# A change to a kernel

A Trainium2 kernel in raw Bass. Each change is traced through the code before it is run; then its result is given, and at the end why.

## The inputs

From the reference program:

~~~python
kernel_name = 'mk_decoder_postln_d1_seqx_r8_b4d205'
~~~

The reference program's inputs, by name, type and shape:

~~~text
x: float32 [32, 64, 128]
ctx_1024: float32 [32, 64, 128]
L0_attn_Wqkv: float32 [384, 128]
L0_attn_Wout: float32 [128, 128]
L0_xattn_Wq: float32 [128, 128]
L0_xattn_bq: float32 [128]
L0_xattn_Wk: float32 [128, 128]
L0_xattn_bk: float32 [128]
L0_xattn_Wv: float32 [128, 128]
L0_xattn_bv: float32 [128]
L0_xattn_Wo: float32 [128, 128]
L0_xattn_bo: float32 [128]
L0_ffn_Wr: float32 [128, 8]
L0_ffn_W1: float32 [8, 128, 512]
L0_ffn_b1: float32 [8, 512]
L0_ffn_W2: float32 [8, 512, 128]
L0_ffn_b2: float32 [8, 128]
~~~

## The kernel

This version passes the check below. Parts that the changes do not touch are left out, as marked.

~~~python
from contextlib import ExitStack
import concourse.bass as bass
from concourse import mybir
import numpy as np
F32 = mybir.dt.float32
ALU = mybir.AluOpType
ACT = mybir.ActivationFunctionType
AX = mybir.AxisListType
P = 128
BATCH, SEQ, D = 32, 64, 128
PAIRS = BATCH // 2
HEADS, DH = 16, 8
SCALE = 1.0 / float(np.sqrt(DH))
SOFTMAX_EPS = 1e-6
CLIP_FLOOR = float(np.exp(-50.0))
LN_EPS = 1e-5
E = 8
FF = 512
FJ = FF // P
TOPK = 2
CAP = int(SEQ / E * 1.25)
PSLOT = 2 * CAP
ESLOT = PAIRS * PSLOT
DSLOT = E * PSLOT
BSLOT = E * CAP
A, B = 0, 1
def need(eng, sem, count):
    if isinstance(count, int) and count <= 0:
        return
    eng.wait_ge(sem, count)
def capped(n):
    return min(n, PAIRS) if isinstance(n, int) else n
def peeled(eng, count, body, first=1):
    for m in range(first):
        body(m)
    with eng.Fori(first, count) as m:
        body(m)
# ... lines 38 to 45 stand in the diff
        run(i)
    for i in range(PAIRS, PAIRS + 3):
        run(i)
def decoder_kernel(nc, t_in, out):
    with ExitStack() as ctx:
        def sb(name, shape):
            return ctx.enter_context(nc.sbuf_tensor(name, shape, F32))
        def sem(name):
            return ctx.enter_context(nc.semaphore(name))
        def sem2(name):
            return [sem(name + "_self"), sem(name + "_cross")]
        xT = sb("xT", [P, PAIRS * P])
        cT = sb("cT", [P, PAIRS * P])
        xnat = sb("xnat", [P, PAIRS, D])
        x1b_all = sb("x1b_all", [P, PAIRS, D])
        x2_all = sb("x2_all", [P, PAIRS, D])
        logits = sb("logits", [P, PAIRS, E])
        ident = sb("ident", [P, P])
        hmask = sb("hmask", [P, 4, SEQ])
        before = sb("before", [P, P])
        rank = sb("rank", [P, E])
        slotno = sb("slotno", [P, PSLOT])
# ... lines 68 to 75 stand in the diff
        bv_cols = sb("bv_cols", [P, P])
        bo_all = sb("bo_all", [P, D])
        wr = sb("wr", [P, E])
        b1 = sb("b1", [P, E, FJ])
        b2 = sb("b2", [P, E])
        mhalf = sb("mhalf", [P, 1])
        xs = [sb(f"xs{n}", [P, 2, 2, SEQ]) for n in (A, B)]
# ... lines 83 to 96 stand in the diff
        VE = [sb(f"VE{n}", [P, 1]) for n in (A, B)]
        RS = [sb(f"RS{n}", [P, 1]) for n in (A, B)]
        XN = [sb(f"XN{n}", [P, D]) for n in (A, B)]
        x2T = sb("x2T", [P, P])
        rmax = sb("rmax", [P, PAIRS])
# ... lines 102 to 110 left out
        x2s = [sb(f"x2s{n}", [P, D]) for n in range(2)]
# ... lines 112 to 114 left out
        w2 = [sb(f"w2_{n}", [P, FJ, D]) for n in range(2)]
        HT = [sb(f"HT{n}", [P, FJ, ESLOT]) for n in range(2)]
        yg_in = [sb(f"yg_in{n}", [P, 4, BSLOT]) for n in range(2)]
        yg = [sb(f"yg{n}", [P, 4, P]) for n in range(2)]
        res = [sb(f"res{n}", [P, D]) for n in range(2)]
        bank = [ctx.enter_context(nc.psum_tensor(f"bank{n}", [P, 512], F32)) for n in range(8)]
        S_bank = [bank[0], bank[1]]
        PT_bank = [bank[2], bank[3]]
        QV_bank = bank[4]
        K_bank = bank[5]
        O_bank = bank[6]
# ... lines 126 to 140 stand in the diff
        ye_done = [sem("ye_done0"), sem("ye_done1")]
        h_done, h_ready_act, h_ready_dve = sem("h_done"), sem("h_ready_act"), sem("h_ready_dve")
        y_ready = [sem("yexp_ready0"), sem("yexp_ready1")]
        x2s_ready = [sem("x2s_ready0"), sem("x2s_ready1")]
        d_done = [sem("d_done0"), sem("d_done1")]
        buf_ready = [sem("buf_ready0"), sem("buf_ready1")]
        ygin_ready = [sem("ygin_ready0"), sem("ygin_ready1")]
        ygt_done = [sem("ygt_done0"), sem("ygt_done1")]
        yg_ready = [sem("yg_ready0"), sem("yg_ready1")]
        c_done = [sem("c_done0"), sem("c_done1")]
        fr_ready, fst, fmv = [sem("fr0"), sem("fr1")], [sem("fst0"), sem("fst1")], [sem("fmv0"), sem("fmv1")]
        fve, frs, res_ready = [sem("fve0"), sem("fve1")], [sem("frs0"), sem("frs1")], [sem("res0"), sem("res1")]
        router, rz_ready, rexp_ready = sem("router"), sem("rz_ready"), sem("rexp_ready")
        chosen_ready, pos_done, disp_ready, gdisp_ready = sem("chosen_ready"), sem("pos_done"), sem("disp_ready"), sem("gdisp_ready")
# ... lines 155 to 161 stand in the diff
            def load(dst, name, s, view=None):
                src = t_in[name] if view is None else view
                sp.dma_start(dst, src).then_inc(s, 16)
                return 1
            half = PAIRS * P // 8
            n = load(xT[:, 0:half], "xT", first_in, t_in["xT"][:, 0:half])
            n += load(wq[A][:], "wq_self", first_in) + load(wk[A][:], "wk_self", first_in)
# ... lines 169 to 179 stand in the diff
            def weights(e, k):
                sp.dma_start(w1[k][:], t_in["w1"][bass.ds(e, 1)].rearrange("o c f -> c (o f)")).then_inc(w_in[k], 16)
                sp.dma_start(w2[k][:], t_in["w2"][bass.ds(e, 1)].rearrange("o (j p) c -> p (o j) c", p=P)).then_inc(w_in[k], 16)
            weights(0, 0)
# ... lines 184 to 188 left out
            with sp.Fori(0, PAIRS // 2) as m:
                for k in range(2):
                    sp.wait_ge(res_ready[k], m + 1)
                    sp.dma_start(out[bass.ds(2 * m + k, 1)].rearrange("o t c -> t (o c)"), res[k][:]).then_inc(out_done, 16)
            sp.wait_ge(out_done, 16 * PAIRS)
        @block.gpsimd
        def _(pool):
            for n in (A, B):
                nc.gpsimd.memset(QZ[n][:], 0.0)
                nc.gpsimd.memset(VB[n][:], 0.0)
# ... lines 199 to 210 stand in the diff
                need(pool, k_done[n], u)
                src = xt_view[n][:, bass.ds(u, 1)].rearrange("p o b k -> p (o b) k")
                nc.gpsimd.tensor_copy(xs[n][:], src.unsqueeze(2).broadcast_to([P, 2, 2, SEQ])).then_inc(xs_ready[n], 1)
# ... lines 214 to 235 stand in the diff
                nc.gpsimd.tensor_copy(x2s[k][:], x2_all[:, bass.ds(p, 1)].rearrange("p o c -> p (o c)"))\
                    .then_inc(x2s_ready[k], 1)
            for k in range(2):
                copy_x2(k, k)
# ... lines 240 to 248 left out
            def copy_yg(p, k):
                d = yg_in[k][:].rearrange("p n (e s) -> p n e s", s=CAP)
                for b in range(2):
                    nc.gpsimd.tensor_copy(d[:, b], yv[:, bass.ds(p, 1), b].rearrange("p o e s -> p (o e) s"))
                    last = nc.gpsimd.tensor_copy(d[:, 2 + b], gv[:, bass.ds(p, 1), b].rearrange("p o e s -> p (o e) s"))
                last.then_inc(ygin_ready[k], 1)
# ... lines 255 to 267 left out
        def _(act):
            def spread_queries(n, u):
                need(act, qv_done[n], u + 1)
                need(act, s_done[n], 2 * u)
                for g in range(4):
                    r = slice(32 * g, 32 * g + 32)
                    src = QV_bank[r, 0:P].rearrange("p (b q) -> p b q", b=2)
                    if n == A:
                        last = nc.scalar.activation(QZ[n][r, :, g], src, ACT.Copy)
                    else:
                        last = nc.scalar.activation(QZ[n][r, :, g], src, ACT.Identity, bias=bias[r, 0:1])
# ... lines 279 to 303 stand in the diff
                    need(act, qv_done[B], u)
                    nc.scalar.activation(x1T[:].rearrange("p b q -> p (b q)"), Y_bank[:, P:2 * P], ACT.Copy)\
                        .then_inc(xt_ready[n], 1)
                else:
                    need(act, lg_done, u)
                    nc.scalar.activation(x2T[:], Y_bank[:, P:2 * P], ACT.Copy).then_inc(xt_ready[n], 1)
            def keep_logits(u):
                need(act, lg_done, u + 1)
                nc.scalar.activation(logits[:, bass.ds(u, 1)].rearrange("p o e -> p (o e)"), Y_bank[:, 2 * P:2 * P + E],
# ... lines 313 to 343 stand in the diff
            bufv = buf[:].rearrange("p e (u s) -> p u e s", s=PSLOT)
            with act.Fori(0, PAIRS // 2) as m:
                act.wait_ge(d_done[0], m + 1)
                nc.scalar.activation(bufv[:, bass.ds(2 * m, 1)].rearrange("p o e s -> p (o e) s"),
                                     bank[0][:, 0:DSLOT].rearrange("p (e s) -> p e s", s=PSLOT), ACT.Copy).then_inc(buf_ready[0], 1)
            def hidden(e, k, j, m):
                act.wait_ge(h_done, FJ * e + j + 1)
                if not isinstance(m, int) or m > 0:
                    act.wait_ge(ye_done[k], m)
                nc.scalar.activation(HT[k][:, j], bank[j][:, 0:ESLOT], ACT.Relu,
                                     bias=b1[:, bass.ds(e, 1), j]).then_inc(h_ready_act, 1)
            def experts(m):
                for k in range(2):
# ... lines 357 to 362 left out
                    nc.scalar.activation(yexp[:, bass.ds(2 * m, 1)].rearrange("p o s -> p (o s)"), bank[4][:, 0:ESLOT],
                                         ACT.Identity, bias=b2[:, bass.ds(2 * m, 1)]).then_inc(y_ready[0], 1)
# ... lines 365 to 367 left out
            def keep_turned(m):
                for k in range(2):
                    act.wait_ge(ygt_done[k], m + 1)
                    need(act, c_done[k], m)
                    nc.scalar.activation(yg[k][0:BSLOT].rearrange("p n c -> p (n c)"), bank[k][0:BSLOT, :], ACT.Copy)\
                        .then_inc(yg_ready[k], 1)
            peeled(act, PAIRS // 2, keep_turned)
        @block.tensor
        def _(pe):
# ... lines 377 to 405 stand in the diff
                need(pe, km_ready[n], u + 1)
                need(pe, z_ready[n], 2 * u + b)
                for gp in range(2):
                    last = mm(S_bank[n][:, 256 * gp:256 * gp + 256], QZ[n][:, b, 2 * gp:2 * gp + 2], KM[n][:, b],
# ... lines 410 to 416 stand in the diff
                last.then_inc(t_done[n], 1)
# ... lines 418 to 525 stand in the diff
            pe.wait_ge(bo_ready, 1)
            pipeline(pe, iteration)
            pe.wait_ge(chosen_ready, 1)
            mm(bank[6][:, 0:PAIRS * E], before[:], chosen[:].rearrange("p u e -> p (u e)"), start=True, stop=True)\
                .then_inc(pos_done, 1)
            pe.wait_ge(disp_ready, 1)
            def dispatch(m):
                for k in range(2):
                    need(pe, x2s_ready[k], m + 1)
                    need(pe, buf_ready[k], m)
                    mm(bank[k][:, 0:DSLOT], x2s[k][:], disp[:, bass.ds(2 * m + k, 1)].rearrange("p o e s -> p (o e s)"),
# ... lines 537 to 547 left out
            def down(e, k, m):
# ... lines 549 to 552 left out
                for j in range(FJ):
                    last = mm(bank[4 + k][:, 0:ESLOT], w2[k][:, j], HT[k][:, j], start=(j == 0), stop=(j == FJ - 1))
                last.then_inc(ye_done[k], 1)
# ... lines 556 to 567 left out
            def turn_pair(k, m):
# ... lines 569 to 571 left out
                for n in range(4):
                    last = nc.tensor.transpose(bank[k][0:BSLOT, P * n:P * n + P], yg_in[k][:, n], ident[:])
                last.then_inc(ygt_done[k], 1)
            def combine(k, m):
                pe.wait_ge(yg_ready[k], m + 1)
                need(pe, fr_ready[k], m)
                for b in range(2):
                    last = mm(bank[6 + k][:, 0:D], yg[k][0:BSLOT, 2 + b], yg[k][0:BSLOT, b], start=(b == 0), stop=(b == 1))
                last.then_inc(c_done[k], 1)
# ... lines 581 to 592 left out
        def _(dve):
            V = nc.vector
            def mask_keys(n, u):
                need(dve, k_done[n], u + 1)
                need(dve, s_done[n], 2 * u)
                src = K_bank[:, 0:P].rearrange("p (b k) -> p b k", b=2)
                if n == A:
                    V.tensor_tensor(KM[n][:], src.unsqueeze(2).broadcast_to([P, 2, 4, SEQ]), headed(hmask[:], 2), ALU.mult)\
                        .then_inc(km_ready[n], 1)
                else:
                    for b in range(2):
                        last = V.scalar_tensor_tensor(KM[n][:, b], headed(src[:, b], 4), bias[:, 1:2], hmask[:],
                                                      ALU.add, ALU.mult)
                    last.then_inc(km_ready[n], 1)
            def row_max(n, u, b):
                need(dve, s_done[n], 2 * u + b + 1)
                V.tensor_reduce(MX[n][:, b], S_bank[n][:].rearrange("p (h k) -> p h k", k=SEQ), AX.X, ALU.max)\
                    .then_inc(mx_ready[n], 1)
            def less_max(n, u, b):
                need(dve, mx_ready[n], 2 * u + b + 1)
# ... lines 613 to 639 stand in the diff
                    x = xnat[:, bass.ds(u, 1)]
                else:
                    need(dve, x1b_ready, u + 1)
                    x = x1b_all[:, bass.ds(u, 1)]
                V.tensor_tensor(R[n][:], Y_bank[:, 0:D], x.rearrange("p o c -> p (o c)"), ALU.add).then_inc(r_ready[n], 1)
                need(dve, r_ready[n], u + 1)
                V.bn_stats(ST[n][:], R[n][:]).then_inc(st_ready[n], 1)
                dve.wait_ge(rest_in, 16 * REST)
                need(dve, st_ready[n], u + 1)
                V.bn_aggr(MV[n][:], ST[n][:]).then_inc(mv_ready[n], 1)
                need(dve, mv_ready[n], u + 1)
                V.tensor_scalar(VE[n][:], MV[n][:, 1:2], LN_EPS, None, ALU.add).then_inc(ve_ready[n], 1)
            def layer_norm(n, u):
                need(dve, rs_ready[n], u + 1)
                need(dve, xt_done[n], u)
                need(dve, x1b_ready if n == A else x2_kept, u)
                V.tensor_scalar(XN[n][:], R[n][:], MV[n][:, 0:1], RS[n][:], ALU.subtract, ALU.mult)\
                    .then_inc(xn_ready[n], 1)
# ... lines 658 to 696 stand in the diff
                count[0] += 1
                ins.then_inc(router, 1)
                dve.wait_ge(router, count[0])
            wide = lambda t: t[:].unsqueeze(2).broadcast_to([P, PAIRS, E])
            dve.wait_ge(lg_ready, PAIRS)
            then(V.tensor_reduce(rmax[:], logits[:], AX.X, ALU.max))
            V.tensor_tensor(rz[:], logits[:], wide(rmax), ALU.subtract).then_inc(rz_ready, 1)
            dve.wait_ge(rexp_ready, 1)
            then(V.tensor_reduce(rmax[:], prob[:], AX.X, ALU.add))
            then(V.reciprocal(rmax[:], rmax[:]))
            then(V.tensor_tensor(prob[:], prob[:], wide(rmax), ALU.mult))
            left = prob
            for k in range(TOPK):
                then(V.tensor_reduce(rmax[:], left[:], AX.X, ALU.max))
                then(V.tensor_tensor(cand[:], left[:], wide(rmax), ALU.is_equal))
                then(V.tensor_tensor(cand[:], cand[:], headed(rank[:], PAIRS), ALU.mult))
# ... lines 713 to 718 left out
            V.tensor_tensor(chosen[:], pick[0][:], pick[1][:], ALU.add).then_inc(chosen_ready, 1)
# ... lines 720 to 724 left out
            V.tensor_tensor(disp[:].rearrange("p u e s -> p (u e) s"), headed(slotno[:], PAIRS * E),
                            flat(place).unsqueeze(2).broadcast_to([P, PAIRS * E, PSLOT]), ALU.is_equal).then_inc(disp_ready, 1)
# ... lines 727 to 732 left out
            V.tensor_tensor(gdisp[:].rearrange("p u e s -> p (u e) s"), disp[:].rearrange("p u e s -> p (u e) s"),
                            flat(gate).unsqueeze(2).broadcast_to([P, PAIRS * E, PSLOT]), ALU.mult).then_inc(gdisp_ready, 1)
# ... lines 735 to 745 left out
            def odd_result(m):
                dve.wait_ge(ye_done[1], m + 1)
                V.tensor_scalar(yexp[:, bass.ds(2 * m + 1, 1)].rearrange("p o s -> p (o s)"), bank[5][:, 0:ESLOT],
                                b2[:, bass.ds(2 * m + 1, 1)], None, ALU.add).then_inc(y_ready[1], 1)
# ... lines 750 to 753 left out
            def sum_stats(k, m):
                dve.wait_ge(c_done[k], m + 1)
                need(dve, res_ready[k], m)
                V.tensor_tensor(R[k][:], bank[6 + k][:, 0:D], x2_all[:, bass.ds(2 * m + k, 1)].rearrange("p o c -> p (o c)"),
                                ALU.add).then_inc(fr_ready[k], 1)
                dve.wait_ge(fr_ready[k], m + 1)
                V.bn_stats(ST[k][:], R[k][:]).then_inc(fst[k], 1)
                dve.wait_ge(rest_in, 16 * REST)
                dve.wait_ge(fst[k], m + 1)
                V.bn_aggr(MV[k][:], ST[k][:]).then_inc(fmv[k], 1)
                dve.wait_ge(fmv[k], m + 1)
                V.tensor_scalar(VE[k][:], MV[k][:, 1:2], LN_EPS, None, ALU.add).then_inc(fve[k], 1)
            def finish(m):
                for k in range(2):
                    sum_stats(k, m)
                for k in range(2):
                    dve.wait_ge(frs[k], m + 1)
                    need(dve, out_done, 32 * m)
                    V.tensor_scalar(res[k][:], R[k][:], MV[k][:, 0:1], RS[k][:], ALU.subtract, ALU.mult)\
                        .then_inc(res_ready[k], 1)
            peeled(dve, PAIRS // 2, finish)
FIRST = 6
REST = 17
def kernel(x, ctx_1024, L0_attn_Wqkv, L0_attn_Wout, L0_xattn_Wq, L0_xattn_bq, L0_xattn_Wk, L0_xattn_bk, L0_xattn_Wv,
           L0_xattn_bv, L0_xattn_Wo, L0_xattn_bo, L0_ffn_Wr, L0_ffn_W1, L0_ffn_b1, L0_ffn_W2, L0_ffn_b2):
# ... lines 779 to 787 stand in the diff
    tok, batch = row % SEQ, row // SEQ
    hh = (row // DH) % 4
    f = np.float32
    slot = np.where(batch[:, None, None] == np.arange(2)[None, :, None], np.arange(CAP)[None, None, :], -2)
    arrays = {
        "xT": c(x.reshape(PAIRS * P, D).T),
# ... lines 794 to 803 stand in the diff
        "w1": c(np.asarray(L0_ffn_W1)), "w2": c(np.asarray(L0_ffn_W2)),
        "b1": c(np.asarray(L0_ffn_b1).reshape(E, FJ, P).transpose(2, 0, 1)),
# ... lines 806 to 811 stand in the diff
    }
    nc = bacc.Bacc("TRN2", target_bir_lowering=False, num_devices=1)
    t_in = {k: nc.dram_tensor(f"in_{k}", v.shape, F32, kind="ExternalInput").ap() for k, v in arrays.items()}
    out = nc.dram_tensor("out", (PAIRS, P, D), F32, kind="ExternalOutput").ap()
    decoder_kernel(nc, t_in, out)
    r = run_bass_kernel_spmd(nc, [{f"in_{k}": v for k, v in arrays.items()}], core_ids=[0])
    return r.results[0]["out"].reshape(BATCH, SEQ, D)
~~~

## The check

Each version is built for the chip and then run in the instruction-level simulator with its race detector on. The run must end, and the outputs must be finite and agree with the reference within bounds. A version can fail by a data race, a semaphore race, a deadlock, NaN or inf, wrong values, a read of memory that it has not written, or a refusal by the build. The simulator fills memory that was never written with NaN and refuses most reads of bytes that still belong to an earlier tile.

## Change 1, to the kernel above

~~~diff
--- before.py
+++ after.py
@@ -38,8 +38,7 @@
 def pipeline(eng, iteration):
     def run(i):
         live = lambda u: not isinstance(u, int) or 0 <= u < PAIRS
-        units = (i, i - 2, i - 1, i - 3)
-        iteration(*[u if live(u) else None for u in units])
+        iteration(*[u if live(u) else None for u in (i, i - 1, i - 2, i - 3)])
     for i in range(4):
         run(i)
     with eng.Fori(4, PAIRS) as i:
@@ -68,8 +67,8 @@
         wq = [sb("wq_self", [P, D]), sb("wq_cross", [P, D])]
         wk = [sb("wk_self", [P, D]), sb("wk_cross", [P, D])]
         wv = [sb("wv_self", [P, D]), sb("wv_cross", [P, D])]
-        wo = [sb("wo_self", [P, 2, D]), sb("wo_cross", [P, 2, D])]
-        wo_full = sb("wo_full", [P, D])
+        wo = [sb("wo_self", [P, D]), sb("wo_cross", [P, D])]
+        ones_sel = sb("ones_sel", [P, 2, 32])
         bias = sb("bias", [P, 4])
         bo_row = sb("bo_row", [1, D])
         ones_row = sb("ones_row", [1, P])
@@ -83,14 +82,13 @@
         x1T = sb("x1T", [P, 2, SEQ])
         QZ = [sb(f"QZ{n}", [P, 2, 4, SEQ]) for n in (A, B)]
         KM = [sb(f"KM{n}", [P, 2, 4, SEQ]) for n in (A, B)]
-        VB = [sb(f"VB{n}", [P, 2, 2, 2, 2, 18]) for n in (A, B)]
+        VB = [sb(f"VB{n}", [P, 8, 96]) for n in (A, B)]
         MX = [sb(f"MX{n}", [P, 2, 8]) for n in (A, B)]
         PZ = [sb(f"PZ{n}", [P, 2, 8, SEQ]) for n in (A, B)]
         PT = [sb(f"PT{n}", [P, 2, 4, P]) for n in (A, B)]
-        DEN = [sb(f"DEN{n}", [P, 8, 2]) for n in (A, B)]
-        REC = [sb(f"REC{n}", [P, 8, 2]) for n in (A, B)]
-        ON = [sb(f"ON{n}", [P, 8, 2, 8]) for n in (A, B)]
-        OT = [sb(f"OT{n}", [P, 2, SEQ]) for n in (A, B)]
+        DEN = sb("DEN", [P, P])
+        REC = [sb(f"REC{n}", [P, P]) for n in (A, B)]
+        ON = [sb(f"ON{n}", [P, P]) for n in (A, B)]
         R = [sb(f"R{n}", [P, D]) for n in (A, B)]
         ST = [sb(f"ST{n}", [P, 6]) for n in (A, B)]
         MV = [sb(f"MV{n}", [P, 2]) for n in (A, B)]
@@ -126,15 +124,15 @@
         Y_bank = bank[7]
         first_in, rest_in, out_done = sem("first_in"), sem("rest_in"), sem("out_done")
         w_in = [sem("w_in0"), sem("w_in1")]
-        zero_ready, ones_ready, bv_ready = sem("zero_ready"), sem("ones_ready"), sem("bv_ready")
+        zero_ready, bv_ready = sem("zero_ready"), sem("bv_ready")
         bo_sum, bo_ready = sem("bo_sum"), sem("bo_ready")
         xs_ready = sem2("xs_ready")
         qv_done, k_done = sem2("qv_done"), sem2("k_done")
         qz_ready, vb_ready, km_ready = sem2("qz_ready"), sem2("vb_ready"), sem2("km_ready")
         s_done, mx_ready, z_ready, p_ready = sem2("s_done"), sem2("mx_ready"), sem2("z_ready"), sem2("p_ready")
+        clip_go, clip_ready = [sem("clip_go0"), sem("clip_go1")], sem("clip_ready")
         t_done, pt_ready, pv_done = sem2("t_done"), sem2("pt_ready"), sem2("pv_done")
-        den_ready, rec_ready, on_ready = sem2("den_ready"), sem2("rec_ready"), sem2("on_ready")
-        ot_done, ot_ready, y_done = sem2("ot_done"), sem2("ot_ready"), sem2("y_done")
+        den_ready, rec_ready, on_ready, y_done = sem("den_ready"), sem2("rec_ready"), sem2("on_ready"), sem2("y_done")
         r_ready, st_ready, mv_ready, ve_ready = sem2("r_ready"), sem2("st_ready"), sem2("mv_ready"), sem2("ve_ready")
         rs_ready, xn_ready, xt_done, xt_ready = sem2("rs_ready"), sem2("xn_ready"), sem2("xt_done"), sem2("xt_ready")
         x1b_ready, x2_kept, lg_done, lg_ready = sem("x1b_ready"), sem("x2_kept"), sem("lg_done"), sem("lg_ready")
@@ -155,7 +153,6 @@
         def headed(ap, n):
             return ap.unsqueeze(1).broadcast_to([ap.shape[0], n, *ap.shape[1:]])
         xt_view = [t[:, :].rearrange("p (u b k) -> p u b k", b=2, k=SEQ) for t in (xT, cT)]
-        O_view = O_bank[:, 0:288].rearrange("p (n g h d) -> p n g h d", n=8, g=2, h=2)
         block = ctx.enter_context(nc.Block())
         @block.sync
         def _(sp):
@@ -169,11 +166,11 @@
             n += load(wv[A][:], "wv_self", first_in) + load(hmask[:], "hmask", first_in)
             n += load(ident[:], "ident", first_in)
             assert n == FIRST
-            n = load(wo[A][:], "wo_self", rest_in) + load(xnat[:], "xnat", rest_in)
+            n = load(wo[A][:], "wo_self", rest_in) + load(ones_sel[:], "ones_sel", rest_in) + load(xnat[:], "xnat", rest_in)
             n += load(xT[:, half:], "xT", rest_in, t_in["xT"][:, half:])
             n += load(cT[:], "cT", rest_in)
             for dst, name in ((wq[B], "wq_cross"), (wk[B], "wk_cross"), (wv[B], "wv_cross"), (wo[B], "wo_cross"),
-                              (wo_full, "wo_full"), (bias, "bias"), (bo_row, "bo_row"), (wr, "wr"), (b1, "b1"),
+                              (bias, "bias"), (bo_row, "bo_row"), (wr, "wr"), (b1, "b1"),
                               (b2, "b2"), (before, "before"), (rank, "rank"), (slotno, "slotno")):
                 n += load(dst[:], name, rest_in)
             assert n == REST
@@ -199,12 +196,6 @@
             nc.gpsimd.memset(mhalf[:], -0.5)
             nc.gpsimd.memset(ones_row[:], 1.0).then_inc(zero_ready, 1)
             pool.wait_ge(zero_ready, 1)
-            for hl in range(2):
-                for n in (A, B):
-                    ones = VB[n][:].rearrange("p b g l h (e j) -> p (b g l h) e j", e=2)
-                    last = nc.gpsimd.memset(ones[64 * hl:64 * hl + 64, :, hl, DH:DH + 1], 1.0)
-                last.then_inc(ones_ready, 1)
-                pool.wait_ge(ones_ready, hl + 1)
             pool.wait_ge(rest_in, 16 * REST)
             nc.gpsimd.tensor_copy(bv_cols[:], bias[:, 2:3].broadcast_to([P, P])).then_inc(bv_ready, 1)
             def stage(n, u):
@@ -214,22 +205,36 @@
             def power(n, u):
                 need(pool, ve_ready[n], u + 1)
                 nc.gpsimd.tensor_tensor(RS[n][:], VE[n][:], mhalf[:], ALU.pow).then_inc(rs_ready[n], 1)
-            def iteration(ha, hb, ta, tb):
-                if ha is not None:
-                    stage(A, ha)
-                if hb is not None:
-                    stage(B, hb)
-                if ta is not None:
-                    power(A, ta)
-                    need(pool, bo_ready, 1) if isinstance(ta, int) else None
-                    need(pool, xn_ready[A], ta + 1)
-                    nc.gpsimd.tensor_tensor(x1b_all[:, bass.ds(ta, 1)].rearrange("p o c -> p (o c)"), XN[A][:],
-                                            bo_all[:], ALU.add).then_inc(x1b_ready, 1)
-                if tb is not None:
-                    power(B, tb)
-                    need(pool, xn_ready[B], tb + 1)
-                    nc.gpsimd.tensor_copy(x2_all[:, bass.ds(tb, 1)].rearrange("p o c -> p (o c)"), XN[B][:])\
-                        .then_inc(x2_kept, 1)
+            def clip(u, b):
+                pool.wait_ge(zero_ready, 1)
+                need(pool, clip_go[b], u + 1)
+                half = PZ[A][:, b].rearrange("p h k -> p (h k)")
+                nc.gpsimd.tensor_scalar(half, half, CLIP_FLOOR, None, ALU.max).then_inc(clip_ready, 1)
+            def keep_x1(u):
+                need(pool, xn_ready[A], u + 1)
+                if isinstance(u, int):
+                    pool.wait_ge(bo_ready, 1)
+                nc.gpsimd.tensor_tensor(x1b_all[:, bass.ds(u, 1)].rearrange("p o c -> p (o c)"), XN[A][:],
+                                        bo_all[:], ALU.add).then_inc(x1b_ready, 1)
+            def keep_x2(u):
+                need(pool, xn_ready[B], u + 1)
+                nc.gpsimd.tensor_copy(x2_all[:, bass.ds(u, 1)].rearrange("p o c -> p (o c)"), XN[B][:])\
+                    .then_inc(x2_kept, 1)
+            def iteration(u0, u1, u2, u3):
+                if u2 is not None:
+                    stage(B, u2)
+                    power(A, u2)
+                if u0 is not None:
+                    stage(A, u0)
+                if u1 is not None:
+                    clip(u1, 0)
+                if u2 is not None:
+                    keep_x1(u2)
+                if u1 is not None:
+                    clip(u1, 1)
+                if u3 is not None:
+                    power(B, u3)
+                    keep_x2(u3)
             pipeline(pool, iteration)
             pool.wait_ge(x2_kept, PAIRS)
             def copy_x2(p, k):
@@ -279,25 +284,21 @@
                 last.then_inc(qz_ready[n], 1)
             def spread_values(n, u):
                 need(act, pv_done[n], 2 * u)
-                src = QV_bank[:, P:3 * P].rearrange("p (m h d) -> p m h d", h=2, d=DH)
-                dst = VB[n][:].rearrange("p b g l h (e j) -> p (b g l h) e j", e=2)
+                src = QV_bank[:, P:3 * P].rearrange("p (m g h d) -> p m g h d", g=2, h=2, d=DH)
+                dst = VB[n][:].rearrange("p m (h j) -> p m h j", h=2)
                 for hl in range(2):
                     r = slice(64 * hl, 64 * hl + 64)
-                    last = nc.scalar.activation(dst[r, :, hl, 0:DH], src[r, :, hl], ACT.Copy)
+                    last = nc.scalar.activation(dst[r, :, :, DH * hl:DH * hl + DH], src[r, :, :, hl], ACT.Copy)
                 last.then_inc(vb_ready[n], 1)
             def exponentials(n, u, b):
                 need(act, z_ready[n], 2 * u + b + 1)
-                nc.scalar.activation(PZ[n][:, b], PZ[n][:, b], ACT.Exp, scale=SCALE).then_inc(p_ready[n], 1)
+                nc.scalar.activation(PZ[n][:, b], PZ[n][:, b], ACT.Exp, scale=SCALE)\
+                    .then_inc(clip_go[b] if n == A else p_ready[n], 1)
             def turned_probs(n, u, b):
                 need(act, t_done[n], 2 * u + b + 1)
                 need(act, pv_done[n], 2 * u + b - 1)
                 nc.scalar.activation(PT[n][:, b].rearrange("p m q -> p (m q)"), PT_bank[n][:], ACT.Copy)\
                     .then_inc(pt_ready[n], 1)
-            def turned_heads(n, u):
-                need(act, ot_done[n], u + 1)
-                need(act, y_done[n], u)
-                nc.scalar.activation(OT[n][:].rearrange("p g q -> p (g q)"), K_bank[:, P:2 * P], ACT.Copy)\
-                    .then_inc(ot_ready[n], 1)
             def turned_x(n, u):
                 need(act, xt_done[n], u + 1)
                 if n == A:
@@ -313,31 +314,33 @@
                                      ACT.Copy).then_inc(lg_ready, 1)
             act.wait_ge(first_in, 16 * FIRST)
             act.wait_ge(zero_ready, 1)
-            act.wait_ge(ones_ready, 2)
-            def iteration(ha, hb, ta, tb):
-                if ha is not None:
-                    spread_queries(A, ha)
-                    spread_values(A, ha)
-                if hb is not None:
-                    if isinstance(hb, int) and hb == 0:
+            def iteration(u0, u1, u2, u3):
+                if u1 is not None:
+                    exponentials(A, u1, 0)
+                    exponentials(A, u1, 1)
+                if u2 is not None:
+                    turned_x(A, u2)
+                    if isinstance(u2, int) and u2 == 0:
                         act.wait_ge(rest_in, 16 * REST)
-                    spread_queries(B, hb)
-                    spread_values(B, hb)
-                if ta is not None:
-                    turned_heads(A, ta)
-                if tb is not None:
-                    turned_heads(B, tb)
-                for b in range(2):
-                    if ha is not None:
-                        exponentials(A, ha, b)
-                    if hb is not None:
-                        exponentials(B, hb, b)
-                        turned_probs(B, hb, b)
-                if ta is not None:
-                    turned_x(A, ta)
-                if tb is not None:
-                    turned_x(B, tb)
-                    keep_logits(tb)
+                    spread_queries(B, u2)
+                    spread_values(B, u2)
+                if u1 is not None:
+                    turned_probs(A, u1, 0)
+                if u2 is not None:
+                    exponentials(B, u2, 0)
+                if u1 is not None:
+                    turned_probs(A, u1, 1)
+                if u2 is not None:
+                    exponentials(B, u2, 1)
+                if u0 is not None:
+                    spread_queries(A, u0)
+                    spread_values(A, u0)
+                if u2 is not None:
+                    turned_probs(B, u2, 0)
+                    turned_probs(B, u2, 1)
+                if u3 is not None:
+                    turned_x(B, u3)
+                    keep_logits(u3)
             pipeline(act, iteration)
             act.wait_ge(rz_ready, 1)
             nc.scalar.activation(prob[:], rz[:], ACT.Exp).then_inc(rexp_ready, 1)
@@ -377,29 +380,17 @@
             mm = nc.tensor.matmul
             def project(n, u):
                 need(pe, xs_ready[n], u + 1)
-                if n == A:
-                    need(pe, vb_ready[A], u)
-                    need(pe, vb_ready[B], u - 2)
-                    q_src = xs[A][:, :, 0]
-                else:
-                    need(pe, vb_ready[A], capped(u + 3))
-                    need(pe, vb_ready[B], u)
+                def bank_read(ready):
+                    need(pe, ready[A], u if n == A else capped(u + 2))
+                    need(pe, ready[B], u - 1 if n == A else u)
+                if n == B:
                     need(pe, xt_ready[A], u + 1)
-                    q_src = x1T[:]
-                mm(QV_bank[:, 0:P], wq[n][:], q_src, start=True, stop=True)
+                bank_read(vb_ready)
+                mm(QV_bank[:, 0:P], wq[n][:], xs[A][:, :, 0] if n == A else x1T[:], start=True, stop=True)
                 for b in range(2):
                     last = mm(QV_bank[:, P * (b + 1):P * (b + 2)], xs[n][:, b], wv[n][:], start=True, stop=True)
                 last.then_inc(qv_done[n], 1)
-                if n == A:
-                    need(pe, km_ready[A], u)
-                    need(pe, km_ready[B], u - 2)
-                    need(pe, ot_ready[A], u - 1)
-                    need(pe, ot_ready[B], u - 3)
-                else:
-                    need(pe, km_ready[A], capped(u + 3))
-                    need(pe, km_ready[B], u)
-                    need(pe, ot_ready[A], u + 1)
-                    need(pe, ot_ready[B], u - 1)
+                bank_read(km_ready)
                 mm(K_bank[:, 0:P], wk[n][:], xs[n][:, :, 0], start=True, stop=True).then_inc(k_done[n], 1)
             def scores(n, u, b):
                 need(pe, qz_ready[n], u + 1)
@@ -410,7 +401,7 @@
                               start=True, stop=True)
                 last.then_inc(s_done[n], 1)
             def turn_probs(n, u, b):
-                need(pe, p_ready[n], 2 * u + b + 1)
+                need(pe, clip_ready if n == A else p_ready[B], 2 * u + b + 1)
                 need(pe, pt_ready[n], 2 * u + b)
                 for m in range(4):
                     last = nc.tensor.transpose(PT_bank[n][:, P * m:P * m + P], PZ[n][:, b, 2 * m:2 * m + 2].rearrange("p h k -> p (h k)"), ident[:])
@@ -418,108 +409,74 @@
             def weigh_values(n, u, b):
                 need(pe, pt_ready[n], 2 * u + b + 1)
                 need(pe, vb_ready[n], u + 1)
-                if n == A:
-                    need(pe, on_ready[A], u)
-                    need(pe, on_ready[B], u - 2)
-                else:
-                    need(pe, on_ready[A], capped(u + 3))
-                    need(pe, on_ready[B], u)
-                for gp in range(2):
+                need(pe, on_ready[A], u if n == A else capped(u + 2))
+                need(pe, on_ready[B], u - 1 if n == A else u)
+                for col, sums in ((0, False), (P, True)):
                     for hp in range(2):
-                        c = 36 * (4 * b + 2 * gp + hp)
-                        last = mm(O_bank[:, c:c + 36], PT[n][:, b, 2 * gp + hp], VB[n][:, b, gp, :, hp],
-                                  start=True, stop=True)
+                        for g in range(4):
+                            w = ones_sel[:, hp] if sums else VB[n][:, 4 * b + g, 32 * hp:32 * hp + 32]
+                            q = SEQ * (g % 2)
+                            last = mm(O_bank[32 * g:32 * g + 32, col + SEQ * b:col + SEQ * b + SEQ], w,
+                                      PT[n][:, b, 2 * (g // 2) + hp, q:q + SEQ], start=(hp == 0), stop=(hp == 1))
                 last.then_inc(pv_done[n], 1)
-            def turn_heads(n, u):
+            def project_out(n, u):
                 need(pe, on_ready[n], u + 1)
                 if n == A:
-                    need(pe, km_ready[A], capped(u + 2))
-                    need(pe, km_ready[B], u)
-                    need(pe, ot_ready[A], u)
-                    need(pe, ot_ready[B], u - 2)
-                else:
-                    need(pe, km_ready[A], capped(u + 4))
-                    need(pe, km_ready[B], capped(u + 2))
-                    need(pe, ot_ready[A], capped(u + 3))
-                    need(pe, ot_ready[B], u)
-                nc.tensor.transpose(K_bank[:, P:2 * P], ON[n][:].rearrange("p m h d -> p (m h d)"), ident[:])\
-                    .then_inc(ot_done[n], 1)
-            def project_out(n, u):
-                pe.wait_ge(rest_in, 16 * REST)
-                need(pe, ot_ready[n], u + 1)
-                if n == A:
-                    need(pe, lg_ready, u - 2)
+                    need(pe, lg_ready, u - 1)
                     need(pe, xt_ready[A], u)
                 else:
-                    need(pe, r_ready[A], capped(u + 3))
                     need(pe, xt_ready[A], capped(u + 2))
                     need(pe, lg_ready, u)
-                for b in range(2):
-                    r = slice(64 * b, 64 * b + 64)
-                    for g in range(2):
-                        last = mm(Y_bank[r, 0:D], OT[n][r, g], wo[n][r, g], start=(g == 0), stop=(g == 1))
-                last.then_inc(y_done[n], 1)
+                mm(Y_bank[:, 0:D], ON[n][:], wo[n][:], start=True, stop=True).then_inc(y_done[n], 1)
             def turn_x(n, u):
                 need(pe, xn_ready[n], u + 1)
-                if n == A:
-                    need(pe, r_ready[B], u - 1)
-                    need(pe, lg_ready, u - 2)
-                else:
-                    need(pe, xt_ready[A], capped(u + 3))
                 nc.tensor.transpose(Y_bank[:, P:2 * P], XN[n][:], ident[:]).then_inc(xt_done[n], 1)
             def route(u):
                 need(pe, xt_ready[B], u + 1)
                 mm(Y_bank[:, 2 * P:2 * P + E], x2T[:], wr[:], start=True, stop=True).then_inc(lg_done, 1)
             pe.wait_ge(first_in, 16 * FIRST)
-            def iteration(ha, hb, ta, tb):
-                if ha is not None:
-                    project(A, ha)
-                if hb is not None:
-                    project(B, hb)
-                if ha is not None:
-                    scores(A, ha, 0)
-                if ta is not None:
-                    if isinstance(ta, int) and ta == 0:
-                        pe.wait_ge(rest_in, 16 * REST)
-                    turn_heads(A, ta)
-                if hb is not None:
-                    scores(B, hb, 0)
-                if tb is not None:
-                    turn_heads(B, tb)
-                if ha is not None:
-                    scores(A, ha, 1)
-                if ta is not None:
-                    project_out(A, ta)
-                if ha is not None:
-                    turn_probs(A, ha, 0)
-                if hb is not None:
-                    scores(B, hb, 1)
-                if tb is not None:
-                    project_out(B, tb)
-                if hb is not None:
-                    turn_probs(B, hb, 0)
-                if ha is not None:
-                    weigh_values(A, ha, 0)
-                    turn_probs(A, ha, 1)
-                if ta is not None:
-                    turn_x(A, ta)
-                if hb is not None:
-                    turn_probs(B, hb, 1)
-                if ha is not None:
-                    weigh_values(A, ha, 1)
-                if tb is not None:
-                    turn_x(B, tb)
-                if hb is not None:
-                    weigh_values(B, hb, 0)
-                if tb is not None:
-                    route(tb)
-                if hb is not None:
-                    weigh_values(B, hb, 1)
+            def iteration(u0, u1, u2, u3):
+                if u1 is not None:
+                    scores(A, u1, 0)
+                if u2 is not None:
+                    project_out(A, u2)
+                if u3 is not None:
+                    weigh_values(B, u3, 0)
+                if u1 is not None:
+                    scores(A, u1, 1)
+                if u3 is not None:
+                    weigh_values(B, u3, 1)
+                if u2 is not None:
+                    turn_x(A, u2)
+                    project(B, u2)
+                if u1 is not None:
+                    turn_probs(A, u1, 0)
+                if u2 is not None:
+                    scores(B, u2, 0)
+                if u1 is not None:
+                    turn_probs(A, u1, 1)
+                    weigh_values(A, u1, 0)
+                if u3 is not None:
+                    project_out(B, u3)
+                if u2 is not None:
+                    scores(B, u2, 1)
+                if u1 is not None:
+                    weigh_values(A, u1, 1)
+                if u0 is not None:
+                    project(A, u0)
+                if u3 is not None:
+                    turn_x(B, u3)
+                if u2 is not None:
+                    turn_probs(B, u2, 0)
+                if u3 is not None:
+                    route(u3)
+                if u2 is not None:
+                    turn_probs(B, u2, 1)
             def bias_out():
                 pe.wait_ge(rest_in, 16 * REST)
                 pe.wait_ge(bv_ready, 1)
                 pe.wait_ge(zero_ready, 1)
-                mm(Y_bank[:, 3 * P:4 * P], bv_cols[:], wo_full[:], start=True, stop=False)
+                mm(Y_bank[:, 3 * P:4 * P], bv_cols[:], wo[B][:], start=True, stop=False)
                 mm(Y_bank[:, 3 * P:4 * P], ones_row[:], bo_row[:], start=False, stop=True).then_inc(bo_sum, 1)
             pe.wait_ge(zero_ready, 1)
             bias_out()
@@ -613,27 +570,17 @@
                 need(dve, t_done[n], 2 * u + b - 1)
                 V.tensor_tensor(PZ[n][:, b], S_bank[n][:].rearrange("p (h k) -> p h k", k=SEQ),
                                 MX[n][:, b].unsqueeze(2).broadcast_to([P, 8, SEQ]), ALU.subtract).then_inc(z_ready[n], 1)
-            def turned_probs(n, u, b):
-                need(dve, t_done[n], 2 * u + b + 1)
-                need(dve, pv_done[n], 2 * u + b - 1)
-                V.tensor_scalar(PT[n][:, b].rearrange("p m q -> p (m q)"), PT_bank[n][:], CLIP_FLOOR, None, ALU.max)\
-                    .then_inc(pt_ready[n], 1)
             def normalise(n, u):
                 need(dve, pv_done[n], 2 * u + 2)
-                need(dve, ot_done[n], u)
-                for g in range(2):
-                    r = slice(64 * g, 64 * g + 64)
-                    den = O_view[r, :, g, :, DH]
-                    last = V.tensor_scalar(DEN[n][r], den, SOFTMAX_EPS if n == A else 0.0, None, ALU.add)
-                last.then_inc(den_ready[n], 1)
-                need(dve, den_ready[n], u + 1)
-                V.reciprocal(REC[n][:], DEN[n][:]).then_inc(rec_ready[n], 1)
+                den = O_bank[:, P:2 * P]
+                if n == A:
+                    V.tensor_scalar(DEN[:], den, SOFTMAX_EPS, None, ALU.add).then_inc(den_ready, 1)
+                    need(dve, den_ready, u + 1)
+                    den = DEN[:]
+                V.reciprocal(REC[n][:], den).then_inc(rec_ready[n], 1)
                 need(dve, rec_ready[n], u + 1)
-                for g in range(2):
-                    r = slice(64 * g, 64 * g + 64)
-                    last = V.tensor_tensor(ON[n][r], O_view[r, :, g, :, 0:DH],
-                                           REC[n][r].unsqueeze(3).broadcast_to([64, 8, 2, DH]), ALU.mult)
-                last.then_inc(on_ready[n], 1)
+                need(dve, y_done[n], u)
+                V.tensor_tensor(ON[n][:], O_bank[:, 0:P], REC[n][:], ALU.mult).then_inc(on_ready[n], 1)
             def residual(n, u):
                 need(dve, y_done[n], u + 1)
                 if n == A:
@@ -658,39 +605,34 @@
             dve.wait_ge(first_in, 16 * FIRST)
             dve.wait_ge(bo_sum, 1)
             V.tensor_copy(bo_all[:], Y_bank[:, 3 * P:4 * P]).then_inc(bo_ready, 1)
-            def iteration(ha, hb, ta, tb):
-                if ha is not None:
-                    mask_keys(A, ha)
-                if hb is not None:
-                    mask_keys(B, hb)
-                if ha is not None:
-                    row_max(A, ha, 0)
-                    less_max(A, ha, 0)
-                if hb is not None:
-                    row_max(B, hb, 0)
-                    less_max(B, hb, 0)
-                if ha is not None:
-                    row_max(A, ha, 1)
-                    less_max(A, ha, 1)
-                if ta is not None:
-                    residual(A, ta)
-                if ha is not None:
-                    turned_probs(A, ha, 0)
-                if hb is not None:
-                    row_max(B, hb, 1)
-                    less_max(B, hb, 1)
-                if ta is not None:
-                    layer_norm(A, ta)
-                if tb is not None:
-                    residual(B, tb)
-                if ha is not None:
-                    turned_probs(A, ha, 1)
-                if tb is not None:
-                    layer_norm(B, tb)
-                if ha is not None:
-                    normalise(A, ha)
-                if hb is not None:
-                    normalise(B, hb)
+            def iteration(u0, u1, u2, u3):
+                if u1 is not None:
+                    row_max(A, u1, 0)
+                    less_max(A, u1, 0)
+                if u2 is not None:
+                    residual(A, u2)
+                if u1 is not None:
+                    row_max(A, u1, 1)
+                    less_max(A, u1, 1)
+                if u2 is not None:
+                    layer_norm(A, u2)
+                if u3 is not None:
+                    normalise(B, u3)
+                if u2 is not None:
+                    mask_keys(B, u2)
+                    row_max(B, u2, 0)
+                    less_max(B, u2, 0)
+                if u3 is not None:
+                    residual(B, u3)
+                if u2 is not None:
+                    row_max(B, u2, 1)
+                    less_max(B, u2, 1)
+                if u3 is not None:
+                    layer_norm(B, u3)
+                if u1 is not None:
+                    normalise(A, u1)
+                if u0 is not None:
+                    mask_keys(A, u0)
             pipeline(dve, iteration)
             count = [0]
             def then(ins):
@@ -779,9 +721,6 @@
     import concourse.bacc as bacc
     from concourse.bass_utils import run_bass_kernel_spmd
     c = np.ascontiguousarray
-    def by_group(w):
-        t = np.asarray(w).T.reshape(2, 2, 32, D).transpose(0, 2, 1, 3).reshape(64, 2, D)
-        return c(np.concatenate([t, t], axis=0))
     x, ctx_1024 = np.asarray(x), np.asarray(ctx_1024)
     wqkv = np.asarray(L0_attn_Wqkv).T
     row = np.arange(P)
@@ -794,10 +733,9 @@
         "cT": c(ctx_1024.reshape(PAIRS * P, D).T),
         "xnat": c(x.reshape(PAIRS, P, D).transpose(1, 0, 2)),
         "wq_self": c(wqkv[:, 0:D]), "wk_self": c(wqkv[:, D:2 * D]), "wv_self": c(wqkv[:, 2 * D:3 * D]),
-        "wo_self": by_group(L0_attn_Wout),
+        "wo_self": c(np.asarray(L0_attn_Wout).T),
         "wq_cross": c(np.asarray(L0_xattn_Wq).T), "wk_cross": c(np.asarray(L0_xattn_Wk).T),
-        "wv_cross": c(np.asarray(L0_xattn_Wv).T), "wo_cross": by_group(L0_xattn_Wo),
-        "wo_full": c(np.asarray(L0_xattn_Wo).T),
+        "wv_cross": c(np.asarray(L0_xattn_Wv).T), "wo_cross": c(np.asarray(L0_xattn_Wo).T),
         "bias": c(np.stack([np.asarray(b) for b in (L0_xattn_bq, L0_xattn_bk, L0_xattn_bv, L0_xattn_bo)], axis=1)),
         "bo_row": c(np.asarray(L0_xattn_bo)[None, :]),
         "wr": c(np.asarray(L0_ffn_Wr)),
@@ -806,6 +744,8 @@
         "b2": c(np.asarray(L0_ffn_b2).T),
         "ident": np.eye(P, dtype=f),
         "hmask": c(np.broadcast_to((hh[:, None, None] == np.arange(4)[None, :, None]), (P, 4, SEQ)).astype(f)),
+        "ones_sel": c(np.broadcast_to((np.arange(4)[None, None, :, None] == 2 * np.arange(2)[None, :, None, None]
+                                       + batch[:, None, None, None]), (P, 2, 4, DH)).reshape(P, 2, 32).astype(f)),
         "before": ((tok[:, None] < tok[None, :]) & (batch[:, None] == batch[None, :])).astype(f),
         "rank": c(np.broadcast_to(E - np.arange(E), (P, E)).astype(f)),
         "slotno": c(slot.reshape(P, PSLOT).astype(f)),
~~~

### Trace

1. The diff in order.
- `pipeline`: units become (i, i-1, i-2, i-3).
- Buffers: `wo` becomes [P, D], `wo_full` goes, and `ones_sel` [P,2,32] is new. `VB` is [P,8,96], `DEN` is one [P,P], `REC` and `ON` are [P,P], and `OT` goes.
- Semaphores: `ones_ready`, `ot_done` and `ot_ready` go. `clip_go[b]` and `clip_ready` come, and `den_ready` becomes single.
- Loads: `ones_sel` in, `wo_full` out. `O_view` goes.
- Pool: the ones memsets go, `clip` comes, and the iteration has a new order.
- ACT: `spread_values` has new indexing, `exponentials` signals `clip_go` for A, `turned_probs` now serves A too, and the order is new.
- PE: new `project` waits, new `weigh_values`, `project_out` in one matmul, new order.
- DVE: new `normalise`, `turned_probs` removed, new order.
- Host: plain transposed `wo`, and the `ones_sel` array.

2. Load counts. The rest loads are wo_self, ones_sel, xnat, the xT remainder and cT (5), four cross weights (9), and eight more from `bias` to `slotno` (17). `REST = 17` holds, and FIRST stays at 6.

3. Is `ones_sel` or `xnat` read before it lands, now that `project_out` no longer waits on `rest_in`? PE runs `bias_out` ahead of the pipeline, and that holds `pe.wait_ge(rest_in, 16 * REST)`. Every later `y_done` follows it, so residual(A,0) reads a loaded `xnat`.

4. Layout of `VB`. The destination column is 48·hp + 8·hl + d. Window 0:32 (hp=0) holds 8·hl+d, and window 32:64 (hp=1) holds 16+8·hl+d after subtracting 32. Both match head j = 2hp+hl inside the 32-row group. The other columns stay zero from the pool memset, and ACT waits for `zero_ready`. `ones_sel` is 1 where j == 2·hp + batch and batch = hl, so each denominator is repeated over its 8 rows. `ON` comes out as feature by token, which is what `wo = Wout.T` contracts. The values agree.

5. Accumulation flags in O_bank. For one column block the order is hp=0 with g=0..3 (start), then hp=1 with g=0..3. Each g writes its own 32-partition quadrant. The Trainium skill's PSUM page says a start clears bits per bank × quadrant, so a start on g=1 leaves g=0's bits alone. The sums block starts only after the value block has finished in that quadrant. No partial sum is lost.

6. Bank reuse for a middle trip i.
- project(A,i) waits for vb/km A ≥ i and B ≥ i-1. B has been projected through unit i-2, count i-1, so all readers are covered.
- project(B,i-2) waits for A ≥ i, and A has reached unit i-1, so that is covered.
- weigh(B,i-3) waits for on_ready[A] ≥ i-1, which covers unit i-2.
- Y_bank: pout(A,i-2) waits for lg_ready ≥ i-3, the last logits read of the previous trip. pout(B,i-3) waits for xt_ready[A] ≥ i-1, the read of turn_x(A,i-2).

Each Y_bank write follows the preceding read.

7. The clip. ACT's exp(A,u,b) raises `clip_go[b]`, pool clips in place in SBUF, and PE waits for `clip_ready` ≥ 2u+b+1. less_max(A,u,b) waits for t_done ≥ 2u+b-1, which is the transpose of (u-1,b), itself after the clip. PZ is ordered. Unit B had no clip before either.

8. Now progress, since all four engines have new orders. Trip i=0 has only u0=0: stage(A,0), project(A,0), spreads, mask_keys(A,0). These run in a chain.
Trip i=1 has u0=1, u1=0. Scores (A,0,0) and (A,0,1) alternate with less_max. Then come exp, clip, turn_probs, turned_probs and weigh, and after them project(A,1) with vb_ready[A] ≥ 1. That completes.

9. Trip i=2: u0=2, u1=1, u2=0, u3=None. PE runs pout(A,0), turn_x(A,0), project(B,0) (xt_ready[A] ≥ 1 from ACT after both exponentials of A), turn_probs(A,1,0) and scores(B,0,0) onward. At the end PE does turn_probs(B,0,0) and then turn_probs(B,0,1). The second waits for pt_ready[B] ≥ 1 from ACT's turned_probs(B,0,0). ACT reaches that after spreading A,2. t_done[B] ends at 2. No wait is stuck.

10. Trip i=3 is the first with u3: u0=3, u1=2, u2=1, u3=0. The upper part proceeds as before:
- PE's scores(B,1,1) needs z_ready[B] ≥ 3, from DVE's less_max(B,1,0).
- project(A,3) needs vb_ready[B] ≥ 2, which spread_values(B,1) gives.
- turn_x(B,0) needs xn_ready[B] ≥ 1. DVE's layer_norm(B,0) gives it once pool's power(B,0) follows clip(2,1).

The tail of the PE order is `turn_x(B, u3)`, `turn_probs(B, u2, 0)`, `route(u3)`, `turn_probs(B, u2, 1)`. The tail of the ACT order is `turned_probs(B, u2, 0)`, `turned_probs(B, u2, 1)`, `turned_x(B, u3)`, `keep_logits(u3)`. Can route(0) be reached and passed?

11. Follow the counts. PE issues turn_probs(B,1,0), so t_done[B] is 3. ACT's turned_probs(B,1,0) needs t_done[B] ≥ 3 and runs. ACT then stands at turned_probs(B,1,1): `need(act, t_done[n], 2 * u + b + 1)` with u=1, b=1, hence 4. The fourth increment comes from PE's turn_probs(B,1,1), which sits behind route(0) in PE's program. PE stands at route(0): `need(pe, xt_ready[B], u + 1)`, hence 1. xt_ready[B] is raised only by ACT's turned_x(B,0), which sits behind turned_probs(B,1,1) in ACT's program. The two waits name each other.

12. Is there a way out? The only increment of t_done is in `turn_probs`, and the only increment of xt_ready[B] is the else branch of `turned_x`. Both are on these two queues. Waits block their own queue, so neither engine steps over. LDWEIGHTS pull-ahead on PE does not pass a semaphore wait. The cycle does not depend on timing.

13. Could another failure come sooner? Operands: `tensor_scalar` on pool stays in SBUF. The O_bank outputs start at 32g with 32 partitions, a legal column tile. ALU reads take at most one PSUM tensor. SBUF grows by about 2.8 KB per partition net, and the total cannot be formed because some buffers are left out. `den_ready` counts only A, one per unit. The single `DEN` is used by one engine behind rec_ready. No race appears in trips 0 to 2.

14. Weighing. Layout, flags, counts and bank waits hold. The PE/ACT cycle at i=3 between route(0) and turned_probs(B,1,1) arises on every schedule, before any output is written. The forecast is a deadlock.

Verdict before the run: it deadlocks (chance of passing: 3 in 100).

### Result

The version deadlocked.

~~~text
DeadlockException: Deadlock detected!
simulate(): machine quiescent with 11 timeline(s) still parked — deadlock:
  Core 0: ACT waits for PE, PE waits for ACT.
  The program has branches, so an instruction said to be still to come may never run.
  Core 0: ACT is stuck at I-488 (EventSemaphore, just before kernel.py:300): t_done_cross (Sem133) is 3 and must be >= 4. PE I-1096 (Matmult, kernel.py:407) would add 1, but comes 5 instructions after I-1090, where PE is stuck; 6 more instructions would add to it.
  Core 0: PE is stuck at I-1090 (Matmult, kernel.py:436): xt_ready_cross (Sem160) is 0 and must be >= 1. ACT I-491 (Activation, kernel.py:310) would add 1, but comes 2 instructions after I-488, where ACT is stuck; 4 more instructions would add to it.
  Core 0: SP is stuck at I-2426 (FusedRegOps, just before kernel.py:178): ye_done0 (Sem165) is 0 and must be >= 1. PE I-1628 (Matmult, kernel.py:511) would add 1, but comes 398 instructions after I-1090, where PE is stuck; 2 more instructions would add to it.
  Core 0: DVE is stuck at I-1952 (TensorReduce, kernel.py:566): s_done_self (Sem121) is 6 and must be >= 7. PE I-1110 (Matmult, kernel.py:400) would add 1, but comes 12 instructions after I-1090, where PE is stuck; 3 more instructions would add to it.
  Core 0: PL is stuck at I-201
~~~

## Trying a fix

Step 11 found this fault: ACT's t_done_cross at 3, needing 4, is `turned_probs(B, 1, 1)`, and PE's xt_ready_cross at 0, needing 1, is `route(0)`. PE's second transpose must precede `route`; swapping these two leaves ACT's order intact.

~~~diff
--- before.py
+++ after.py
@@ -469,8 +469,8 @@
                 if u2 is not None:
                     turn_probs(B, u2, 0)
+                if u2 is not None:
+                    turn_probs(B, u2, 1)
                 if u3 is not None:
                     route(u3)
-                if u2 is not None:
-                    turn_probs(B, u2, 1)
             def bias_out():
                 pe.wait_ge(rest_in, 16 * REST)
~~~

PE's `turn_probs(B, u2, 1)` now waits only for `turned_probs(B, u2, 0)`, which ACT reaches first; ACT can then raise xt_ready[B] for `route`. No count changes, and `keep_logits` still precedes the next trip's `project_out(A, u2)` through lg_ready. A full middle trip and the drain find no second cycle. The main remaining risk is a race or wrong value that the deadlock hid, possibly in the left-out lines. Chance of passing: 87 in 100.

The patched version passed the check.

The pass confirms that the swap cures the cycle in the simulator (not run on a chip). It gives up only `route` between the two B transposes. Two phrases of the try are too strong. "Must precede" is not so: ACT's `turned_x` could have gone ahead of its second `turned_probs` instead. "Waits only" omits `p_ready[B]`, which `exponentials(B, u2, 1)` raises earlier on ACT. No hidden race or wrong value appeared.

## Why change 1 failed

The rule comes from the code: on in-order queues, an increment that sits behind a wait cannot help to satisfy that wait, neither directly nor through a wait on another queue that depends on it. Before the change ACT also ran both `turned_probs(B, hb, b)` ahead of `turned_x(B, tb)`, but PE issued `turn_probs(B, hb, 1)` ahead of `route(tb)`. The debugging-hangs page of the Trainium skill names unsatisfiable semaphore waits as a cause of hangs, so a chip would hang as well.

The trace in hindsight. The forecast of a deadlock was right, and steps 10 to 12 decided it. Recounted: 17 rest loads, `t_done[B]` at 2 after trip 2, and net SBUF growth of 704 floats, or 2816 bytes per partition.

Step 12's remark on LDWEIGHTS and semaphore waits rests on nothing in the code shown. The case does not need it, since the missing increment stands on a transpose that PE's program places after the blocked `route`. Step 13 left the SBUF total open because of left-out lines; the patched version was built and simulated, which settles that.

The pass of the patched version supports the layout, flag, bank-reuse and clip findings of steps 4 to 7, in the simulator.

To carry over. When a change reorders stages inside a software-pipelined iteration on several in-order queues, run each shape of trip, the filling and draining ones too, and above all the first in which every stage is live. For each wait, follow the increments that it cannot do without back through the waits that stand ahead of them on their own queues. If that chain, over two queues or more, comes back to the wait itself, the program deadlocks.
